# A change to a kernel

A Trainium2 kernel in raw Bass. Each change is traced through the code before it is run; then its result is given, and at the end why.

## The inputs

From the reference program:

~~~python
kernel_name = 'mk_xattn_ffn_d4_seqx_r8_3784f4'
~~~

The reference program's inputs, by name, type and shape:

~~~text
x: float32 [8, 256, 128]
ctx_1024: float32 [8, 512, 128]
fside_BxS2_0: float32 [8, 512]
mask_Bx1xSxS2_ik0: int32 [8, 1, 256, 512]
mask_BxS2_bf1: bool [8, 512]
L0_ffn_router_w: float32 [16, 128]
L0_ffn_router_b: float32 [16]
L0_ffn_w1: float32 [512, 128]
L0_ffn_b1: float32 [512]
L0_ffn_w2: float32 [128, 512]
L0_ffn_b2: float32 [128]
L1_xattn_Wv: float32 [128, 128]
L1_xattn_Wk: float32 [128, 128]
L1_xattn_Wq: float32 [128, 128]
L1_xattn_Wo: float32 [128, 128]
L1_xattn_bo: float32 [128]
L1_ffn_norm1_w: float32 [128]
L1_ffn_w1: float32 [512, 128]
L1_ffn_act_scale: float32 [1]
L1_ffn_act_bias: float32 [1]
L1_ffn_norm2_w: float32 [512]
L1_ffn_w2: float32 [128, 512]
L2_xattn_Wq: float32 [1024, 128]
L2_xattn_Wkv: float32 [2048, 128]
L2_xattn_Wout: float32 [128, 1024]
L2_xattn_b_out: float32 [128]
L2_ffn_wqkv: float32 [2, 128, 1536]
L2_ffn_q_scale: float32 [2, 64]
L2_ffn_k_scale: float32 [2, 64]
L2_ffn_wo: float32 [2, 512, 128]
L2_ffn_ln_g: float32 [2, 128]
L2_ffn_ln_b: float32 [2, 128]
L2_ffn_w1: float32 [2, 128, 682]
L2_ffn_b1: float32 [2, 682]
L2_ffn_w2: float32 [2, 341, 128]
L2_ffn_b2: float32 [2, 128]
L3_xattn_wq: float32 [128, 128]
L3_xattn_bq: float32 [128]
L3_xattn_wk: float32 [128, 128]
L3_xattn_bk: float32 [128]
L3_xattn_wv: float32 [128, 128]
L3_xattn_bv: float32 [128]
L3_xattn_wo: float32 [128, 128]
L3_xattn_bo: float32 [128]
L3_ffn_clip_x: float32 [1]
L3_ffn_clip_down: float32 [1]
L3_ffn_w_gate: float32 [352, 128]
L3_ffn_w_up: float32 [352, 128]
L3_ffn_w_down: float32 [128, 352]
~~~

## The kernel

This version passes the check below. Parts that the changes do not touch are left out, as marked.

~~~python
import numpy as np
import concourse.bass as bass
from concourse import mybir
from contextlib import ExitStack
F32 = mybir.dt.float32
BF16 = mybir.dt.bfloat16
I32 = mybir.dt.int32
U8 = mybir.dt.uint8
ACT = mybir.ActivationFunctionType
ALU = mybir.AluOpType
AX = mybir.AxisListType
P = 128
B = 8
D = 128
S = 256
KV = 512
# ... lines 17 to 26 left out
        self.sem = ctx.enter_context(nc.semaphore(name))
        self.before = 0
# ... lines 29 to 59 left out
class Machine:
    def __init__(self, nc, ctx, dram):
# ... lines 62 to 104 left out
        self.max_spread = sig("max_spread")
# ... lines 106 to 160 left out
        self.step = sig("step")
# ... lines 162 to 165 left out
        self.consts = {}
def sbuf(m, ctx, name, shape, dt=F32):
    return ctx.enter_context(m.nc.sbuf_tensor(name, shape, dt))
def psum(m, ctx, name, shape, dt=F32):
    return ctx.enter_context(m.nc.psum_tensor(name, shape, dt))
CONSTS = [("minus_half", 64), ("ident", P), ("spread4", 4 * P), ("spread2", 8 * P),
          ("ones", P), ("band", 3 * P), ("shift", P), ("last", P),
# ... lines 173 to 175 left out
def load_constants(m, ctx):
    nc, d = m.nc, m.dram
    widths = dict(CONSTS)
    c = sbuf(m, ctx, "consts", [P, sum(widths.values())])
    m.consts_bf = sbuf(m, ctx, "consts_bf", [P, sum(widths[n] for n in CONSTS_BF)], BF16)
    at = at_bf = 0
    for name, w in CONSTS:
        m.consts[name] = c[:, at:at + w]
        if name == CONSTS_BF[0]:
            m.consts_source = c[:, at:at + m.consts_bf.shape[1]]
        if name in CONSTS_BF:
            m.consts[name + "_bf"] = m.consts_bf[:, at_bf:at_bf + w]
            at_bf += w
        at += w
    with nc.Block() as block:
        @block.sync
        def _(sp):
            sp.dma_start(m.x, d["x"].rearrange("(t p) d -> p t d", p=P)).then_inc(m.loaded.sem, 16)
            sp.dma_start(c[:, 0:FIRST_CONSTS], d["consts"][:, 0:FIRST_CONSTS]).then_inc(m.loaded.sem, 16)
            sp.dma_start(c[:, FIRST_CONSTS:], d["consts"][:, FIRST_CONSTS:]).then_inc(m.tables_loaded.sem, 16)
# ... lines 196 to 212 left out
class Norm:
    def __init__(self, m, ctx, tiles, tag, buffers=2, dummies=0):
# ... lines 215 to 243 left out
    def pool(self, pool, b):
        m, half = self.m, self.tiles // 2
        for w in range(2):
            pool.wait_ge(*m.var_eps.after(2 * b + w + 1))
            pool.tensor_tensor(self.rs[:, w * half:w * half + half], self.ve[:, w * half:w * half + half],
                               m.consts["minus_half"][:, 0:half], ALU.pow).then_inc(m.row_rstd.sem, 1)
# ... lines 250 to 253 left out
def l0_cross_attention(m):
    nc, d, x, k = m.nc, m.dram, m.x, m.consts
    with ExitStack() as ctx:
        sb = lambda name, shape, dt=F32: sbuf(m, ctx, f"{name}_l0x", shape, dt)
# ... lines 258 to 266 left out
        ring = Ring([psum(m, ctx, f"ring{n}_l0x", [P, 512]) for n in range(2)], m.filled, m.drained, 0, lead=TURNS)
        first = lambda f: (0, 0, f - ring.lead)
        s_ps = [psum(m, ctx, f"s_ps{j}_l0x", [P, KV]) for j in range(TPB)]
        t_ps = [psum(m, ctx, f"t_ps{j}_l0x", [P, KV]) for j in range(TPB)]
        y_ps = [psum(m, ctx, f"y_ps{u}_l0x", [P, TPB * D]) for u in range(2)]
        with nc.Block() as block:
# ... lines 273 to 287 left out
            def _(dve):
# ... lines 289 to 294 left out
                with dve.Fori(0, PAIRS) as i:
                    for u in range(2):
                        b = 2 * i + u
                        for j in range(TPB):
                            dve.wait_ge(*m.turned.after(TPB * b + j + 1))
                            dve.tensor_copy(pT[j][:].rearrange("p c t -> p (c t)"), t_ps[j][:]).then_inc(m.turned_copied.sem, 1)
# ... lines 301 to 305 left out
                        for j in range(TPB):
                            ins = dve.scalar_tensor_tensor(out=x[:, TPB * b + j, :], in0=y_ps[u][:, j * D:(j + 1) * D],
# ... lines 308 to 332 left out
            def _(pe):
# ... lines 334 to 343 left out
                with pe.Fori(0, PAIRS) as i:
                    for u in range(2):
                        b = 2 * i + u
                        pe.wait_ge(*m.streamed[1 - u].after(32 * (i + u + 1)))
                        for j in range(TPB):
                            pe.wait_ge(*m.probs_ready.after(TPB * b + j + 1))
                            pe.wait_ge(*m.turned_copied.after(TPB * b + j - 1))
                            for c in range(CPB):
                                ins = pe.transpose(t_ps[j][:, c * P:(c + 1) * P], probs[j][:, c * P:(c + 1) * P], k["ident"])
                            ins.then_inc(m.turned.sem, 1)
                            scores(i + u, 1 - u, j)
                        pe.wait_ge(*m.pv_copied.after(b - 1))
                        for j in range(TPB):
                            pe.wait_ge(*m.turned_copied.after(TPB * b + j + 1))
                            for c in range(CPB):
                                ins = pe.matmul(y_ps[u][:, j * D:(j + 1) * D], pT[j][:, c, :], rows[:, bass.ds(CPB * b + c, 1), :],
                                                start=(c == 0), stop=(c == CPB - 1))
                        ins.then_inc(m.pv_done.sem, 1)
        norm.close(1)
        ring.close()
        for s, n in ((m.streamed[0], 32 * (PAIRS + 1)), (m.streamed[1], 32 * PAIRS), (m.zeroed, 1), (m.h_moved, B + 2),
# ... lines 365 to 370 stand in the diff
        if pe is not None:
            pe.wait_ge(*m.normed.after(4 * f + 4))
            pe.wait_ge(*ring.free(*at))
            for j in range(4):
                ins = pe.transpose(ring.bank(*at[1:])[:, j * P:(j + 1) * P], src[:, 4 * f + j, :], m.consts["ident"])
            ins.then_inc(ring.fills(*at[1:]), 1)
        if act is not None:
            act.wait_ge(*ring.full(*at))
            act.activation(dst[:, f * 512:(f + 1) * 512], ring.bank(*at[1:])[:], ACT.Copy).then_inc(ring.drains(*at[1:]), 1)
def l0_block_ffn(m):
    nc, d, x, k = m.nc, m.dram, m.x, m.consts
    pairs = m.first_pairs = FirstPairs(m)
    m.first_bits = FirstBits(m, pairs)
    keys = m.first_keys = FirstKeys(m, "l1x", biased=False)
    keys.takes(d["L1_xattn_Wk"])
    NB, TOP, HC = 16, 4, 4
    LOW, CHOSEN = -3.0e38, 3.0e38
    T, BT = B * S, 512
    STEPS, TS = T // BT, BT // P
    with ExitStack() as ctx:
        sb = lambda name, shape, dt=F32: sbuf(m, ctx, f"{name}_l0f", shape, dt)
# ... lines 392 to 406 left out
        ring = Ring([psum(m, ctx, f"ring{n}_l0f", [P, BT]) for n in range(4)], m.filled, m.drained, HC // 2, lead=TURNS + 1)
        first = lambda f: (0, 0, f - ring.lead)
        yT_ps = [psum(m, ctx, f"yT_ps{u}_l0f", [P, BT]) for u in range(2)]
        y_ps = [psum(m, ctx, f"y_ps{u}_l0f", [P, BT]) for u in range(2)]
        assert STEPS == PAIRS
        with nc.Block() as block:
# ... lines 413 to 430 left out
            def _(dve):
# ... lines 432 to 459 left out
                with dve.Fori(0, STEPS // 2) as i:
                    for u in range(2):
                        dve.wait_ge(*m.turned.after(2 * i + u + 1))
                        tiles = x[:, bass.ds(TS * (2 * i + u), TS), :]
                        dve.tensor_tensor(tiles, y_ps[u][:].rearrange("p (t d) -> p t d", d=D), tiles, ALU.add)\
# ... lines 465 to 467 left out
            def _(act):
                turn_all(m, None, act, ring, first, None, xnT)
                keys.scalar(act, [t[:] for t in y_ps])
# ... lines 471 to 486 left out
            def _(pe):
                turn_all(m, pe, None, ring, first, norm.xn[0], None)
                keys.tensor(pe, [t[:] for t in y_ps])
# ... lines 490 to 504 left out
                for w in range(2):
# ... lines 506 to 508 left out
                    for j in range(NT // 2):
                        ins = pe.transpose(bank[0:NB, j * P:(j + 1) * P], chosen[:, w * NT // 2 + j, :], k["ident_bf"])
# ... lines 511 to 513 left out
                with pe.Fori(0, STEPS) as i:
                    for c in range(HC):
                        pe.wait_ge(*ring.free(i, 0, SPREAD + c))
                        pe.matmul(ring.bank(0, SPREAD + c)[:], k["spread4_bf"][:, c * P:(c + 1) * P], chosenT[:, bass.ds(i * BT, BT)],
                                  start=True, stop=True).then_inc(ring.fills(0, SPREAD + c), 1)
                with pe.Fori(0, STEPS // 2) as i:
# ... lines 520 to 526 left out
                    for u in range(2):
# ... lines 528 to 530 left out
                        for t in range(TS):
                            ins = pe.transpose(y_ps[u][:, t * D:(t + 1) * D], yT[u][:, t * P:(t + 1) * P], k["ident"])
# ... lines 533 to 547 left out
class FirstKeys:
    STACK = [(0, 0, 0), (8, 0, 1), (16, 1, 0), (24, 1, 1), (32, 0, 2), (40, 2, 0)]
    def __init__(self, m, tag, biased):
        self.held = ExitStack()
        sb = lambda name, shape, dt=F32: sbuf(m, self.held, f"{name}_{tag}_first", shape, dt)
# ... lines 553 to 561 left out
        self.ones = sb("ones", [3, KV], BF16)
# ... lines 563 to 581 left out
    def move(self, sp):
# ... lines 583 to 586 left out
        for b in range(2):
            if b == 0:
                sp.wait_ge(*self.ones_set)
                for kT in self.kT:
                    for r in (self.ones_row, 64 + self.ones_row):
                        sp.dma_start(kT[r:r + 3, :, :], self.ones[:].unsqueeze(1).to_broadcast([3, HEADS // 2, KV]))\
# ... lines 593 to 620 left out
    def gpsimd(self, pool):
        m = self.m
        pool.memset(self.zero[:], 0.0).then_inc(m.first_keys_zeroed.sem, 1)
        pool.memset(self.ones[:], 1.0).then_inc(m.first_keys_ones.sem, 1)
# ... lines 625 to 641 left out
def pair_attention(m, tag, wq, wk, wv, wo, bo, bq=None, bk=None, bv=None, mask=None, mask_t=None, key_bias=None, follow=None):
    nc, d, x, k = m.nc, m.dram, m.x, m.consts
# ... lines 644 to 672 left out
    with ExitStack() as ctx:
        sb = lambda name, shape, dt=F32: sbuf(m, ctx, f"{name}_{tag}", shape, dt)
# ... lines 675 to 709 left out
        st_ps = [psum(m, ctx, f"st_ps{n}_{tag}", [P, 2, 512]) for n in range(2)]
        s_ps = [psum(m, ctx, f"s_ps{n}_{tag}", [P, KV]) for n in range(2)]
        pv_ps = psum(m, ctx, f"pv_ps_{tag}", [P, 512])
        misc = psum(m, ctx, f"misc_{tag}", [P, 512])
# ... lines 714 to 729 left out
        with nc.Block() as block:
            @block.sync
            def _(sp):
# ... lines 733 to 760 left out
                def set_ones(n):
                    for w in range(2):
                        if n == 2:
                            sp.dma_start(kT[n][64 * w + R1:64 * w + R2, :, :], first.ones[:].unsqueeze(1).to_broadcast([3, PP, KV]))\
                                .then_inc(m.stack_landed[n].sem, 16)
                        if biased:
                            sp.dma_start(q[n][64 * w + 48:64 * w + 51, :, :], first.ones[:, 0:S].unsqueeze(1).to_broadcast([3, PP, S]))\
# ... lines 768 to 899 left out
            def _(dve):
# ... lines 901 to 950 left out
                if bv is not None:
                    dve.wait_ge(*m.loaded.after(NLOAD))
                    dve.tensor_scalar(bv_all[:], k["ones"], bv_s[:, 0:1], None, ALU.mult).then_inc(m.ready_made.sem, 1)
# ... lines 954 to 1043 left out
            def _(pe):
                def fill(job, b, half):
# ... lines 1046 to 1065 left out
                    if job == MX:
                        pe.wait_ge(*m.max_split.after(2 * b + half + 1))
                        for j in range(TPB):
                            ins = pe.matmul(misc[0:24, j * P:(j + 1) * P], mparts[:, j].rearrange("p w r n -> p (w r n)"), k["ident_bf"],
# ... lines 1070 to 1082 left out
                def mask_scores(t, j):
# ... lines 1084 to 1088 left out
                    for w in range(2):
                        pe.matmul(st_ps[j][:, w, :], k["ident_bf"], maskT_b[b % 2][:, 2 * j:2 * j + 2, :].rearrange("p c t -> p (c t)"),
# ... lines 1091 to 1134 left out
                if bv is None:
                    pe.matmul(misc[:, 0:D], k["ones"][0:1, :], bo_s[:], start=True, stop=True).then_inc(m.bo_turned.sem, 1)
                else:
                    pe.wait_ge(*m.ready_made.after(2))
                    pe.matmul(misc[:, 0:D], k["ones"][0:1, :], bo_s[:], start=True, stop=False)
# ... lines 1140 to 1173 left out
class FirstPairs:
    def __init__(self, m):
        self.held = ExitStack()
        sb = lambda name, shape, dt=F32: sbuf(m, self.held, f"{name}_l2x_first", shape, dt)
# ... lines 1178 to 1180 left out
    def extend(self):
        sb = lambda name, shape, dt=F32: sbuf(self.m, self.held, f"{name}_l2x_first", shape, dt)
# ... lines 1183 to 1204 left out
class FirstBits:
    EPS_NORM, EPS_Q, QMAX = 1e-8, 1e-5, 127.0
# ... lines 1207 to 1226 left out
    def power(self, pool, b):
        m, cols = self.m, slice(TPB * b, TPB * (b + 1))
        pool.wait_ge(*m.out_eps.after(b + 1))
        pool.tensor_tensor(self.rs[:, cols], self.ve[:, cols], m.consts["minus_half"][:, 0:TPB], ALU.pow).then_inc(m.out_rstd.sem, 1)
    def square_power(self, pool, b):
        m, cols = self.m, slice(TPB * b, TPB * (b + 1))
        pool.wait_ge(*m.bits_squares.after(b + 1))
        pool.tensor_tensor(self.rr[:, cols], self.ms[:, cols], m.consts["minus_half"][:, 0:TPB], ALU.pow).then_inc(m.bits_powers.sem, 1)
# ... lines 1235 to 1271 left out
    def scales(self, dve, b):
# ... lines 1273 to 1278 left out
        dve.tensor_scalar(am, am, self.EPS_Q, None, ALU.max).then_inc(m.bits_step.sem, 1)
# ... lines 1280 to 1295 left out
class FirstLocal:
    SHIFT, TURN, QK, V = 0, 1, 2, 2 + 2 * TPB
    JOBS = V + TPB
    def __init__(self, m, pairs):
        NH, HD = 8, 64
        self.held = ExitStack()
        sb = lambda name, shape, dt=F32: sbuf(m, self.held, f"{name}_l2a_first", shape, dt)
# ... lines 1303 to 1315 left out
    def load(self, sp, layer):
        m, d = self.m, self.m.dram
        sp.dma_start(self.wqkv[:], d["L2_ffn_wqkv"][layer]).then_inc(m.local_loaded.sem, 16)
        for w, name in enumerate(("L2_ffn_q_scale", "L2_ffn_k_scale")):
            sp.dma_start(self.scales[:, w, :], d[name][layer].partition_broadcast(P)).then_inc(m.local_loaded.sem, 16)
    def fill(self, pe, n, out, empty):
        m, k = self.m, self.m.consts
# ... lines 1323 to 1350 left out
    def power(self, pool, j):
        m, cols = self.m, slice(j * 2 * self.NH, (j + 1) * 2 * self.NH)
        pool.wait_ge(*m.local_squares_ready.after(j + 1))
        pool.tensor_tensor(self.rn[:, cols], self.ssc[:, cols], m.consts["minus_half"][:, 0:2 * self.NH], ALU.pow).then_inc(m.local_powers.sem, 1)
    def tables(self, dve):
        m, k, HD = self.m, self.m.consts, self.HD
# ... lines 1357 to 1398 left out
def wide_attention(m):
    nc, d, x, k = m.nc, m.dram, m.x, m.consts
# ... lines 1401 to 1423 left out
    before = [(XT, 0, 0), (Q, 0, 0)]
# ... lines 1425 to 1429 left out
    with ExitStack() as ctx:
        sb = lambda name, shape, dt=F32: sbuf(m, ctx, f"{name}_l2x", shape, dt)
# ... lines 1432 to 1449 left out
        inv_rest, nothing = sb("inv_rest", [P, TPB * HEADS]), sb("nothing", [P, TPB * HEADS])
# ... lines 1451 to 1456 left out
        ring = [psum(m, ctx, f"ring{n}_l2x", [P, 512]) for n in range(RING)]
        s_ps = [psum(m, ctx, f"s_ps{n}_l2x", [P, KV]) for n in range(2)]
        t_ps = [psum(m, ctx, f"t_ps{n}_l2x", [P, KV]) for n in range(2)]
        bank = lambda job: ring[number[job] % RING]
# ... lines 1461 to 1473 left out
        with nc.Block() as block:
# ... lines 1475 to 1523 left out
            def _(dve):
# ... lines 1525 to 1605 left out
                for b in range(B):
                    for s in range(STEPS):
# ... lines 1608 to 1611 left out
                        for c in (2 * s, 2 * s + 1):
# ... lines 1613 to 1616 left out
                            dve.tensor_copy(pT[g % 2][:, hh, :, j * P:(j + 1) * P], t_ps[c % 2][:].rearrange("p (c t) -> p c t", t=P))\
# ... lines 1618 to 1680 left out
            def _(pe):
                def fill(job):
# ... lines 1683 to 1728 left out
                    if f == SUMS:
                        for j in range(TPB):
                            ins = pe.matmul(out[0:3 * HEADS, j * P:(j + 1) * P], inv_parts[:, j].rearrange("p r h -> p (r h)"), k["ident_bf"],
# ... lines 1732 to 1740 left out
                                                stop=(g == NG - 1))
                    ins.then_inc(fills(job), 1)
                def scores(b, s):
                    if s == 0 and b > 0:
                        for of in queries(b):
                            pe.wait_ge(*empty(of))
                    if (b, s) > (0, 0):
                        pe.wait_ge(*m.max_ready.after(UNITS * b + 2 * s))
                    if (b, s) == (0, 1):
                        for of in between:
                            pe.wait_ge(*empty(of))
                    for n in (2 * s, 2 * s + 1):
                        g, j, hh = unit(n)
                        rows = slice(hd * hh, hd * (hh + 1))
                        pe.matmul(s_ps[n % 2][:], q[b % 2][rows, g, j * P:(j + 1) * P], kT[b % 2][rows, g, :], start=True, stop=True)\
                            .then_inc(m.scores_ready.sem, 1)
                def turn_probs(b, s):
                    pe.wait_ge(*m.probs_ready.after(UNITS * b + 2 * s + 2))
                    for n in (2 * s, 2 * s + 1):
                        if (b, s) > (0, 0):
                            pe.wait_ge(*m.unit_copied[n % 2].after(STEPS * b + s))
# ... lines 1762 to 1767 stand in the diff
                scores(0, 0)
                for job in between:
                    fill(job)
                for b in range(B):
                    for s in range(STEPS):
                        if ahead(b, s)[0] < B:
                            scores(*ahead(b, s))
                        turn_probs(b, s)
                        for job in steps[b, s]:
                            fill(job)
                for job in behind:
                    fill(job)
        for n in range(RING):
            for s in (m.filled[n], m.drained[n]):
                s.before += len(range(n, len(jobs), RING))
        for s, n in ((m.loaded, 16), (m.step, 1), (m.ready_made, 1), (m.mask_landed[0], 16), (m.bias_loaded, 16),
                     (m.row_stats, NT), (m.row_moments, NT), (m.var_eps, 2), (m.row_rstd, 2), (m.normed, NT),
                     (m.streamed[0], 16 * (B // 2 - 1)), (m.streamed[1], 16 * (B // 2)), (m.mask_ready, B),
                     (m.bias_added, B), (m.scores_ready, UNITS * B), (m.max_ready, UNITS * B), (m.probs_ready, UNITS * B), (m.turned, UNITS * B),
                     (m.unit_copied[0], STEPS * B), (m.unit_copied[1], STEPS * B),
# ... lines 1788 to 1795 left out
class FirstQuant:
    I, QMAX = 352, 127.0
    ROWS = [min(P, 352 - c * P) for c in range(-(-352 // P))]
    NC, LAST = len(ROWS), ROWS[-1]
    def __init__(self, m):
        local, NC, I = m.local, self.NC, self.I
# ... lines 1802 to 1809 left out
        def cut(*shape):
            size = int(np.prod(shape))
            piece = m.first_pairs.wq[:, at[0]:at[0] + size]
            at[0] += size
            return piece if len(shape) == 1 else piece.rearrange("p (a b) -> p a b", b=shape[-1])
# ... lines 1815 to 1827 left out
        m, x, step = self.m, self.m.x, self.m.quant_step
# ... lines 1829 to 1850 left out
    def weights(self, dve, part):
# ... lines 1852 to 1854 left out
        step = m.quant_step
# ... lines 1856 to 1890 left out
        if part == 7 + 2 * NC:
            dve.tensor_scalar(self.diag, m.consts["ident"], dscale, None, ALU.mult).then_inc(m.quant_ready.sem, 1)
    def power(self, pool, b):
        m, cols = self.m, slice(TPB * b, TPB * (b + 1))
        pool.wait_ge(*m.out_eps.after(b + 1))
        pool.tensor_tensor(self.rs[:, cols], self.ve[:, cols], m.consts["minus_half"][:, 0:TPB], ALU.pow).then_inc(m.out_rstd.sem, 1)
# ... lines 1897 to 1908 left out
def l1_bit_ffn(m):
    nc, d, x, k = m.nc, m.dram, m.x, m.consts
    H = 512
    HC = H // P
    STEPS = 4
    TS = NT // STEPS
    EPS_NORM, EPS_Q, QMAX = FirstBits.EPS_NORM, FirstBits.EPS_Q, FirstBits.QMAX
    pairs, bits = m.first_pairs, m.first_bits
    pairs.extend()
    with ExitStack() as ctx:
        sb = lambda name, shape, dt=F32: sbuf(m, ctx, f"{name}_l1f", shape, dt)
        w, am_x = bits.w, bits.am
        wq = sb("wq", [P, 2, H], BF16)
        n2w = sb("n2w", [P, H])
        gain, offset = sb("gain", [P, 1]), sb("offset", [P, 1])
        wsum, wmean, wscale = sb("wsum", [P, 2]), sb("wmean", [P, 2]), sb("wscale", [P, 2])
        cc_x, ss, ms, rr, am, iv, qs, cc = [sb(name, [P, NT]) for name in ("cc_x", "ss", "ms", "rr", "am", "iv", "qs", "cc")]
        junk = sb("junk", [P, TS, H])
        xqT = sb("xqT", [P, NT * P], BF16)
        h, hr, hq = sb("h", [P, NT, H]), sb("hr", [P, NT, H]), sb("hq", [P, NT, H], BF16)
        hqT = sb("hqT", [P, NT, H], BF16)
# ... lines 1930 to 1936 stand in the diff
        for i in range(STEPS):
            jobs += [("hidden", TS * i + j) for j in range(TS)]
            lo = (VALUES if i < 2 else KEYS)[0] + TS * (i % 2)
            jobs += [("pairs", n) for n in range(lo, lo + TS)]
        number = {job: n for n, job in enumerate(jobs)}
        with nc.Block() as block:
            @block.sync
            def _(sp):
                for dst, src in ((n2w[:], d["L1_ffn_norm2_w"][0, :].partition_broadcast(P)),
                                 (gain[:], d["L1_ffn_act_scale"][0, :].partition_broadcast(P)),
                                 (offset[:], d["L1_ffn_act_bias"][0, :].partition_broadcast(P))):
                    sp.dma_start(dst, src).then_inc(m.loaded.sem, 16)
                pairs.sync(sp)
                sp.wait_ge(*m.first_pairs_loaded.after(48))
                pairs.sync_queries(sp)
                sp.wait_ge(*m.loaded.after(48))
            @block.gpsimd
            def _(pool):
                bits.power(pool, B - 1)
                bits.square_power(pool, B - 1)
                for i in range(STEPS):
# ... lines 1958 to 1961 left out
            def _(dve):
                def quantise_hidden(i):
# ... lines 1964 to 1969 left out
                    dve.tensor_tensor(r, r, n2w[:].unsqueeze(1).to_broadcast([P, TS, H]), ALU.mult).then_inc(m.step.sem, 1)
                    dve.wait_ge(*m.squares_summed.after(TS * (i + 1)))
                    dve.tensor_scalar(small(ms), small(ss), 1.0 / H, EPS_NORM, ALU.mult, ALU.add).then_inc(m.squares_ready.sem, 1)
# ... lines 1973 to 1978 left out
                    dve.tensor_scalar(small(am), small(am), EPS_Q, None, ALU.max).then_inc(m.step.sem, 1)
                    dve.wait_ge(*m.step.after(at + 5))
                    dve.reciprocal(small(iv), small(am)).then_inc(m.step.sem, 1)
                    dve.tensor_scalar(small(cc), small(am), 1.0 / QMAX, wmean[:, 1:2], ALU.mult, ALU.mult).then_inc(m.scales_ready.sem, 1)
                    dve.wait_ge(*m.step.after(at + 6))
                    dve.scalar_tensor_tensor(out=small(qs), in0=small(iv), scalar=QMAX, in1=small(rr), op0=ALU.mult, op1=ALU.mult).then_inc(m.step.sem, 1)
                    dve.wait_ge(*m.step.after(at + 7))
                    for j in range(TS * i, TS * (i + 1)):
                        dve.tensor_scalar(hr[:, j, :], hr[:, j, :], qs[:, j:j + 1], MAGIC, ALU.mult, ALU.add).then_inc(m.step.sem, 1)
                    dve.wait_ge(*m.step.after(at + 7 + TS))
                    dve.tensor_scalar(hq[:, rows, :], r, MAGIC, QMAX, ALU.subtract, ALU.min).then_inc(m.hidden_quantised.sem, 1)
                def add_output(i):
                    dve.wait_ge(*m.pv_done.after(i + 1))
                    dve.wait_ge(*m.scales_ready.after(2 + i + 1))
                    for j in range(TS):
                        t = TS * i + j
                        ins = dve.scalar_tensor_tensor(out=x[:, t, :], in0=y_ps[:, j * D:(j + 1) * D], scalar=cc[:, t:t + 1], in1=x[:, t, :],
                                                       op0=ALU.mult, op1=ALU.add)
                    ins.then_inc(m.x_updated.sem, 1)
                def scale_inputs(lo, hi):
                    dve.tensor_scalar(cc_x[:, lo:hi], am_x[:, lo:hi], 1.0 / QMAX, wmean[:, 0:1], ALU.mult, ALU.mult).then_inc(m.scales_ready.sem, 1)
                dve.tensor_reduce(wsum[:], w, AX.X, ALU.add, apply_absolute_value=True).then_inc(m.ready_made.sem, 1)
                bits.scales(dve, B - 2)
# ... lines 2002 to 2008 stand in the diff
                for n in range(2):
                    dve.tensor_scalar(w[:, n, :], w[:, n, :], wscale[:, n:n + 1], MAGIC, ALU.mult, ALU.add).then_inc(m.step.sem, 1)
                dve.wait_ge(*m.step.after(4))
                dve.tensor_scalar(w, w, MAGIC, 1.0, ALU.subtract, ALU.min).then_inc(m.step.sem, 1)
                dve.wait_ge(*m.step.after(5))
                dve.tensor_scalar(wq[:], w, -1.0, None, ALU.max).then_inc(m.ready_made.sem, 1)
                scale_inputs(0, 2 * TPB * 3)
                bits.round(dve, B - 2)
                for offset_of in (6, 7, 8, 10, 12):
                    bits.vector(dve, B - 1, offset_of)
                bits.scales(dve, B - 1)
                bits.round(dve, B - 1)
                scale_inputs(2 * TPB * 3, NT)
                dve.wait_ge(*m.loaded.after(48))
                quantise_hidden(0)
                for i in range(1, STEPS):
                    quantise_hidden(i)
                    add_output(i - 1)
                add_output(STEPS - 1)
                dve.wait_ge(*m.x_updated.after(STEPS))
            @block.scalar
            def _(act):
                def copy_inputs(f):
                    act.wait_ge(*m.x_turned.after(f + 1))
                    act.activation(xqT[:, f * 512:(f + 1) * 512], t_ps[f % 2][:, 0:256].bitcast(BF16), ACT.Copy).then_inc(m.turned_copied.sem, 1)
# ... lines 2034 to 2060 left out
                def copy_hidden(i):
                    for u in range(2):
                        act.wait_ge(*m.turned.after(2 * i + u + 1))
                        act.activation(hqT[:, TS * i + 2 * u:TS * i + 2 * u + 2, :].rearrange("p t n -> p (t n)"), t_ps[u][:].bitcast(BF16), ACT.Copy)\
# ... lines 2065 to 2082 left out
            def _(pe):
                def turn_inputs(f):
# ... lines 2085 to 2087 left out
                    for j in range(TS):
                        ins = pe.transpose(t_ps[f % 2][:].bitcast(BF16)[:, j * P:(j + 1) * P], bits.xq[:, TS * f + j, :], k["ident_bf"])
# ... lines 2090 to 2105 left out
                        pairs.product(pe, jobs[n][1], ring[n % TS][:]).then_inc(m.filled[n % TS].sem, 1)
                def turn_hidden(i):
                    pe.wait_ge(*m.hidden_quantised.after(i + 1))
                    for u in range(2):
                        pe.wait_ge(*m.turned_copied.after(2 * i + u + 3))
                        for j in range(2):
                            for c in range(HC):
                                ins = pe.transpose(t_ps[u][:].bitcast(BF16)[:, (j * HC + c) * P:(j * HC + c + 1) * P],
                                                   hq[:, TS * i + 2 * u + j, c * P:(c + 1) * P], k["ident_bf"])
                        ins.then_inc(m.turned.sem, 1)
                def output(i):
                    if i:
                        pe.wait_ge(*m.x_updated.after(i))
                    for u in range(2):
                        pe.wait_ge(*m.turned_copied.after(4 + 2 * i + u + 1))
                        for j in range(2):
                            t = 2 * u + j
                            for c in range(HC):
                                ins = pe.matmul(y_ps[:, t * D:(t + 1) * D], hqT[:, TS * i + t, c * P:(c + 1) * P],
                                                wq[:, 1, c * D:(c + 1) * D], start=(c == 0), stop=(c == HC - 1))
                    ins.then_inc(m.pv_done.sem, 1)
# ... lines 2127 to 2150 stand in the diff
        bits.close()
        for s, n in ((m.loaded, 48), (m.ready_made, 2), (m.max_spread, 1), (m.step, SETUP + ROW_STEPS * STEPS),
                     (m.squares_ready, STEPS), (m.powers_ready, STEPS), (m.scales_ready, 2 + STEPS),
                     (m.squares_summed, NT), (m.h_squared, STEPS), (m.hidden_quantised, STEPS), (m.x_turned, 4), (m.turned, 2 * STEPS),
                     (m.turned_copied, 4 + 2 * STEPS), (m.pv_done, STEPS), (m.x_updated, STEPS)):
            s.before += n
        for s in m.filled[0:TS] + m.drained[0:TS]:
            s.before += len(jobs) // TS
def shift_tokens(m, pe, dve, act, ring, first, hb):
    x, k = m.x, m.consts
    half, tiles = D // 2, NT // 2
    if dve is not None:
        dve.tensor_copy(hb[:, :, 0:half], x[:, :, 0:half]).then_inc(m.unshifted.sem, 1)
    for w in range(2):
        at = first(w)
        bank = ring.bank(*at[1:])[:].rearrange("p (t e) -> p t e", e=half)
        if pe is not None:
            pe.wait_ge(*ring.free(*at))
            pe.matmul(bank, k["shift"], x[:, tiles * w:tiles * (w + 1), half:D], start=True, stop=False)
            pe.matmul(bank[:, 1:tiles:2, :], k["last"], x[:, tiles * w:tiles * (w + 1):2, half:D], start=False, stop=True)\
                .then_inc(ring.fills(*at[1:]), 1)
# ... lines 2172 to 2174 left out
def local_attention(m, layer):
    nc, d, x, k = m.nc, m.dram, m.x, m.consts
# ... lines 2177 to 2202 left out
    with ExitStack() as ctx:
        sb = lambda name, shape, dt=F32: sbuf(m, ctx, f"{name}_l2a{layer}", shape, dt)
# ... lines 2205 to 2215 left out
        inv, inv_rest, nothing = [sb(n, [P, TPB * NH]) for n in ("inv", "inv_rest", "nothing")]
# ... lines 2217 to 2222 left out
        ring = Ring([psum(m, ctx, f"ring{n}_l2a{layer}", [P, 512]) for n in range(RING)], m.filled, m.drained, PER,
# ... lines 2224 to 2226 left out
        s_ps = [psum(m, ctx, f"s_ps{n}_l2a{layer}", [P, 512]) for n in range(DEEP)]
        t_ps = [psum(m, ctx, f"t_ps{n}_l2a{layer}", [P, 512]) for n in range(2)]
# ... lines 2229 to 2242 left out
        with nc.Block() as block:
            @block.sync
            def _(sp):
                sp.dma_start(wo[:], d["L2_ffn_wo"][layer].rearrange("(g p) n -> p g n", p=P)).then_inc(m.loaded.sem, 16)
                if layer == 1:
# ... lines 2248 to 2290 left out
            def _(dve):
# ... lines 2292 to 2347 left out
                def attend(i, u, left=2):
                    b = 2 * i + u
                    at = lambda f: turn(i, u, f)
                    for s in range(STEPS):
# ... lines 2352 to 2357 left out
                        dve.tensor_copy(pT[s % 2][:, 0].rearrange("p c t -> p (c t)"), t_ps[0][:, 0:BAND]).then_inc(m.unit_copied[0].sem, 1)
# ... lines 2359 to 2382 left out
            def _(act):
# ... lines 2384 to 2442 left out
                def attend(i, u, left=2):
                    b = 2 * i + u
                    for s in range(STEPS):
                        act.wait_ge(*ring.full(*group_before(i, u, s)))
                        act.wait_ge(*m.turned.after(NH * b + 2 * s + 2))
                        act.activation(pT[s % 2][:, 1].rearrange("p c t -> p (c t)"), t_ps[1][:, 0:BAND], ACT.Copy).then_inc(m.unit_copied[1].sem, 1)
# ... lines 2449 to 2466 left out
            def _(pe):
                def fill(i, u, f, at, prepares=None, unused=False):
# ... lines 2469 to 2494 left out
                    elif f == SUMS:
                        pe.wait_ge(*m.inv_split.after(b + 1))
                        pe.wait_ge(*ring.free(*at))
                        for j in range(TPB):
                            ins = pe.matmul(bank[0:3 * HEADS, j * P:(j + 1) * P], inv_parts[:, j].rearrange("p r h -> p (r h)"), k["ident_bf"],
# ... lines 2500 to 2512 left out
                                ins = pe.matmul(bank[:, j * D:(j + 1) * D], o[1 - u][:, g, j * P:(j + 1) * P], wo[:, g, :], start=(g == 0),
                                                stop=(g == NG - 1))
                    else:
                        of, g = (1 - u, NG - 1) if f == LAST else (u, f - GROUP)
                        for copied in m.unit_copied:
                            pe.wait_ge(*copied.after(STEPS * b + (0 if f == LAST else g + 1)))
                        pe.wait_ge(*ring.free(*at))
                        for c in range(TPB):
                            for hh in range(2):
                                rows = slice(HD * hh, HD * (hh + 1))
                                vc = v[of][:, c, (2 * g + hh) * HD:(2 * g + hh + 1) * HD]
                                if c == 0:
                                    ins = pe.matmul(bank[rows, 0:S], vc, pT[g % 2][:, hh, 0:2, :].rearrange("p c t -> p (c t)"),
                                                    start=True, stop=False)
                                else:
                                    ins = pe.matmul(bank[rows, P:S], vc, pT[g % 2][:, hh, 2, :], start=False, stop=True)
                    ins.then_inc(ring.fills(*at[1:]), 1)
                def scores(i, u, g):
                    halves = [(s_ps[hh], slice(HD * hh, HD * (hh + 1))) for hh in range(2)]
                    for out, rows in halves:
# ... lines 2533 to 2538 stand in the diff
                    pe.wait_ge(*ring.empty(*prepared(0, f)))
                scores(0, 0, 0)
                for w in range(SHIFTS):
                    at, tiles = shifted(w), of_rest(w)
                    pe.wait_ge(*ring.free(*at))
                    out = ring.bank(*at[1:])[:, 0:REST // 2 * D // 2].rearrange("p (t e) -> p t e", e=D // 2)
                    pe.matmul(out, k["shift"], x[:, tiles, D // 2:D], start=True, stop=False)
                    pe.matmul(out[:, 1:REST // 2:2, :], k["last"], x[:, tiles.start:tiles.stop:2, D // 2:D], start=False, stop=True)\
                        .then_inc(ring.fills(*at[1:]), 1)
                pe.wait_ge(*m.unshifted.after(1))
                for w in range(SHIFTS):
                    pe.wait_ge(*ring.empty(*shifted(w)))
                for f in range(TURNS):
                    at = turned(f)
                    pe.wait_ge(*ring.free(*at))
                    for j in range(4):
                        ins = pe.transpose(ring.bank(*at[1:])[:, j * P:(j + 1) * P], hb[:, 2 * TPB + 4 * f + j, :], k["ident"])
                    ins.then_inc(ring.fills(*at[1:]), 1)
                pe.wait_ge(*m.loaded.after(16))
                pe.wait_ge(*m.zeroed.after(10))
                pe.wait_ge(*m.ready_made.after(2))
                def attend(i, u, left=2):
                    b = 2 * i + u
                    for s in range(STEPS):
# ... lines 2563 to 2569 left out
                        for n in (2 * s, 2 * s + 1):
                            pe.wait_ge(*m.unit_copied[n % 2].after(STEPS * b + s))
                            for c in range(3):
                                ins = pe.transpose(t_ps[n % 2][:, c * P:(c + 1) * P], probs[n % (2 * DEEP)][:, c * P:(c + 1) * P], k["ident"])
# ... lines 2574 to 2592 left out
def gelu_ffn(m, layer, total=None):
    nc, d, x, k = m.nc, m.dram, m.x, m.consts
    keys = m.first_keys if layer == 0 else None
    if keys:
        keys.takes(d["L3_xattn_wk"], d["L3_xattn_bk"], d["time_bias"])
    local = m.local if layer == 0 else None
# ... lines 2599 to 2601 left out
    T, BT = B * S, 512
# ... lines 2603 to 2605 left out
    with ExitStack() as ctx:
        sb = lambda name, shape, dt=F32: sbuf(m, ctx, f"{name}_l2f{layer}", shape, dt)
# ... lines 2608 to 2619 left out
        ring = [psum(m, ctx, f"ring{n}_l2f{layer}", [P, BT]) for n in range(RING)]
        turn_ps = [psum(m, ctx, f"turn_ps{u}_l2f{layer}", [P, BT]) for u in range(2)]
        y_ps = [psum(m, ctx, f"y_ps{u}_l2f{layer}", [P, BT]) for u in range(2)]
# ... lines 2623 to 2631 left out
        bank = lambda n: ring[n % RING]
# ... lines 2633 to 2639 left out
        with nc.Block() as block:
            @block.sync
            def _(sp):
                sp.dma_start(w1[:], d["L2_ffn_w1"][layer]).then_inc(m.loaded.sem, 16)
                for dst, src in ((lg, d["L2_ffn_ln_g"]), (lb, d["L2_ffn_ln_b"])):
                    sp.dma_start(dst[:], src[layer].rearrange("(p o) -> p o", o=1)).then_inc(m.loaded.sem, 16)
                for c, r in enumerate(ROWS):
                    for w in range(2):
                        lo = w * HID + c * P
                        sp.dma_start(b1[0:r, w, c:c + 1], d["L2_ffn_b1"][layer, lo:lo + r].rearrange("(p o) -> p o", o=1))\
                            .then_inc(m.loaded.sem, 16)
                sp.dma_start(b2[:], d["L2_ffn_b2"][layer].partition_broadcast(P)).then_inc(m.bias_loaded.sem, 16)
                for c, r in enumerate(ROWS):
                    sp.dma_start(w2[0:r, c, :], d["L2_ffn_w2"][layer, c * P:c * P + r, :]).then_inc(m.qk_loaded.sem, 16)
# ... lines 2654 to 2668 left out
            def _(dve):
# ... lines 2670 to 2693 left out
                def add_output(i):
                    dve.wait_ge(*m.bias_added.after(i + 1))
                    dve.wait_ge(*m.pv_done.after(i + 1))
                    dve.tensor_tensor(x[:, tiles(i), :], y_ps[i % 2][:].rearrange("p (t d) -> p t d", d=D), x[:, tiles(i), :], ALU.add)\
# ... lines 2698 to 2736 left out
            def _(act):
                def copy_turned(i):
                    act.wait_ge(*m.x_turned.after(i + 1))
                    act.activation(hT[:, cols(i)], turn_ps[i % 2][:], ACT.Identity, bias=lb[:, 0:1], scale=lg[:, 0:1])\
# ... lines 2741 to 2760 left out
                for i in range(NB):
# ... lines 2762 to 2769 left out
                    if keys and i == 0:
                        keys.scalar(act, [t[:] for t in y_ps])
            @block.tensor
            def _(pe):
                def turn(i):
# ... lines 2775 to 2777 left out
                    for j in range(TB):
                        ins = pe.transpose(turn_ps[i % 2][:, j * P:(j + 1) * P], hn[:, TB * i + j, :], k["ident"])
# ... lines 2780 to 2783 left out
                        pe.wait_ge(*m.turned_copied.after(i + 1))
                    for w, lo in ((0, HID), (1, 0)):
                        n = number(i, c, w)
                        pe.wait_ge(*free(n))
                        pe.matmul(bank(n)[0:r, :], w1[:, lo + c * P:lo + c * P + r], hT[:, cols(i)], start=True, stop=True).then_inc(fills(n), 1)
                def output(i):
                    for c in range(NC):
                        pe.wait_ge(*empty(number(i, c, 1)))
                    if i >= 2:
                        pe.wait_ge(*m.x_updated.after(i - 1))
                    if i == 0:
                        pe.wait_ge(*m.qk_loaded.after(16 * NC))
                        if keys:
                            pe.wait_ge(*m.first_keys_copied.after(2))
                    for t in range(TB):
                        for c, r in enumerate(ROWS):
                            ins = pe.matmul(y_ps[i % 2][:, t * D:(t + 1) * D], prod[0:r, c, (TB * i + t) * P:(TB * i + t + 1) * P], w2[0:r, c, :],
                                            start=(c == 0), stop=(c == NC - 1))
                    ins.then_inc(m.pv_done.sem, 1)
                for i in range(NB):
# ... lines 2804 to 2809 stand in the diff
                    for n in behind.get((i, c), ()):
                        at = index[LOCAL, n]
                        if n == local.SHIFT:
                            pe.wait_ge(*m.x_updated.after(1))
                        pe.wait_ge(*free(at))
                        local.fill(pe, n, bank(at), empty_local).then_inc(fills(at), 1)
                for i in range(NB):
                    hidden(i, 0)
                    fill_local(i, 0)
                    hidden(i, 1)
                    fill_local(i, 1)
                    if i + 1 < NB:
                        turn(i + 1)
                    hidden(i, 2)
                    fill_local(i, 2)
                    if keys and i == 0:
                        keys.tensor(pe, [t[:] for t in y_ps])
# ... lines 2827 to 2832 stand in the diff
            local.close()
        for n in range(RING):
            for s in (m.filled[n], m.drained[n]):
                s.before += len(range(n, len(jobs), RING))
        for s, n in ((m.loaded, 16 * (3 + 2 * NC)), (m.bias_loaded, 16), (m.qk_loaded, 16 * NC), (m.unshifted, NB), (m.row_stats, NT),
                     (m.row_moments, NT), (m.var_eps, NB), (m.row_rstd, NB), (m.normed, NT), (m.x_turned, NB), (m.turned_copied, NB),
                     (m.bias_added, NB), (m.pv_done, NB), (m.x_updated, NB), (m.step, NB if total is not None else 0)):
            s.before += n
def l2_local_transformer(m):
    x = m.x
    m.first_keys = FirstKeys(m, "l3x", biased=True)
    m.x, m.y_padded = m.local.y, m.local.y_padded
    for layer in range(2):
        local_attention(m, layer)
        gelu_ffn(m, layer, total=x if layer == 1 else None)
    m.x = x
def l3_quantised_ffn(m):
    nc, d, x, k = m.nc, m.dram, m.x, m.consts
    quant = m.first_quant
    I, ROWS, NC, LAST, QMAX = quant.I, quant.ROWS, quant.NC, quant.LAST, quant.QMAX
    T, BT = B * S, 512
    NB, TB = T // BT, BT // P
    with ExitStack() as ctx:
        sb = lambda name, shape, dt=F32: sbuf(m, ctx, f"{name}_l3f", shape, dt)
# ... lines 2857 to 2866 left out
        g_ps = [psum(m, ctx, f"g_ps{c}_l3f", [P, BT]) for c in range(NC)]
        u_ps = [psum(m, ctx, f"u_ps{c}_l3f", [P, BT]) for c in range(NC)]
        y_ps = [psum(m, ctx, f"y_ps{u}_l3f", [P, BT]) for u in range(2)]
        w_bank, wd_bank, d_bank, max_banks = g_ps[0], g_ps[1], g_ps[2], (y_ps[1], y_ps[0])
        SCALED = 10
        with nc.Block() as block:
# ... lines 2873 to 2881 left out
            def _(dve):
                def find_scale(n, src, at):
# ... lines 2884 to 2886 left out
                    dve.wait_ge(*m.max_spread.after(n + 1))
# ... lines 2888 to 2916 left out
                def add_output(n):
# ... lines 2918 to 2921 left out
                    dve.tensor_tensor(part[u][:], y_ps[u][:].rearrange("p (t d) -> p t d", d=D),
# ... lines 2923 to 2949 left out
            def _(act):
                act.activation(sig[:], quant.clips, ACT.Sigmoid).then_inc(m.act_step.sem, 1)
                act.activation(hT[LAST:P, :, NC - 1, :], k["ones"][LAST:P, 0:1].unsqueeze(1).to_broadcast([P - LAST, NB, BT]), ACT.Copy, scale=0.0)\
# ... lines 2953 to 2963 left out
                def copy_turned(n):
                    act.wait_ge(*m.x_turned.after(n + 1))
                    act.activation(xqT[:, n * BT:(n + 1) * BT], y_ps[n % 2][:, 0:BT // 2].bitcast(BF16), ACT.Copy)\
# ... lines 2967 to 2984 left out
            def _(pe):
                bank = w_bank[:, 0:I].bitcast(BF16)
                for n in range(2):
                    for c, r in enumerate(ROWS):
                        ins = pe.transpose(bank[:, n * I + c * P:n * I + c * P + r], quant.wq[0:r, n, c, :], k["ident_bf"][0:r, 0:r])
                ins.then_inc(m.turned.sem, 1)
                bank = wd_bank[:, 0:NC * D // 2].bitcast(BF16)
                for c, r in enumerate(ROWS):
                    ins = pe.transpose(bank[0:r, c * D:(c + 1) * D], quant.wdq[:, c * P:c * P + r], k["ident_bf"])
                ins.then_inc(m.turned.sem, 1)
                def spread_max(n):
# ... lines 2996 to 2998 left out
                    pe.matmul(max_banks[n][:, P:P + 1], k["ones"][0:1, :], peak[0:1, n:n + 1], start=True, stop=True)\
                        .then_inc(m.max_spread.sem, 1)
                def turn(n):
# ... lines 3002 to 3004 left out
                    bank = y_ps[n % 2][:, 0:BT // 2].bitcast(BF16)
                    for j in range(TB):
                        ins = pe.transpose(bank[:, j * P:(j + 1) * P], xq[:, TB * n + j, :], k["ident_bf"])
# ... lines 3008 to 3023 left out
                pe.matmul(d_bank[:, 0:D], k["ones"], quant.diag, start=True, stop=True)
                pe.wait_ge(*m.turned_copied.after(3 + NB))
                spread_max(1)
                for n in range(NB):
# ... lines 3028 to 3031 left out
                    for t in range(TB):
                        for c, r in enumerate(ROWS):
                            ins = pe.matmul(y_ps[u][:, t * D:(t + 1) * D], hq[0:r, n, c, t * P:(t + 1) * P],
                                            wdT[0:r, c, :], start=(c == 0), stop=(c == NC - 1))
                    ins.then_inc(m.pv_done.sem, 1)
        for s, n in ((m.loaded, 16 * NB), (m.step, SCALED + 3), (m.act_step, 2), (m.zeroed, 1), (m.turned, 2), (m.turned_copied, 3 + NB),
                     (m.row_max, 2), (m.max_turned, 2), (m.max_found, 2), (m.max_spread, 2), (m.x_quantised, NB),
# ... lines 3039 to 3053 left out
def shape_constants():
# ... lines 3055 to 3057 left out
    c["ones"] = np.ones((P, P), f)
# ... lines 3059 to 3080 left out
    sign = np.concatenate([-np.ones(32, f), np.ones(32, f)])
# ... lines 3082 to 3092 left out
def lay_out(inputs):
# ... lines 3094 to 3096 left out
    ctx = np.concatenate([i["ctx_1024"], np.zeros((AHEAD, KV, D), np.float32)]).reshape(-1, D)
# ... lines 3098 to 3118 left out
    a["consts"] = shape_constants()
    return {n: np.ascontiguousarray(v) for n, v in a.items()}
def kernel(**inputs):
# ... lines 3122 to 3125 left out
    dram = {n: nc.dram_tensor(f"in_{n}", v.shape, mybir.dt.from_np(v.dtype), kind="ExternalInput").ap()
# ... lines 3127 to 3131 left out
~~~

## The check

Each version is built for the chip and then run in the instruction-level simulator with its race detector on. The run must end, and the outputs must be finite and agree with the reference within bounds. A version can fail by a data race, a semaphore race, a deadlock, NaN or inf, wrong values, a read of memory that it has not written, or a refusal by the build. The simulator fills memory that was never written with NaN and refuses most reads of bytes that still belong to an earlier tile.

## Change 1, to the kernel above

~~~diff
--- before.py
+++ after.py
@@ -365,6 +365,10 @@
                      (m.scores_ready, NT + TPB), (m.max_ready, NT + TPB), (m.probs_ready, NT + TPB), (m.turned, NT),
                      (m.turned_copied, NT), (m.sums_inverted, B), (m.pv_done, B), (m.pv_copied, B)):
             s.before += n
+def stay_awake(m, pe, out, n):
+    k = m.consts
+    for i in range(n):
+        pe.matmul(out, k["ident_bf"], k["spread4_bf"][:, 0:out.shape[1]], start=(i == 0), stop=(i == n - 1))
 def turn_all(m, pe, act, ring, first, src, dst, at0=0):
     for f in range(NT // 4):
         at = first(at0 + f)
@@ -1762,6 +1766,7 @@
                         for c in range(CPB):
                             ins = pe.transpose(t_ps[n % 2][:, c * P:(c + 1) * P], probs[n % 4][:, c * P:(c + 1) * P], k["ident"])
                         ins.then_inc(m.turned.sem, 1)
+                stay_awake(m, pe, t_ps[1][:], 5)
                 for job in before:
                     fill(job)
                 pe.wait_ge(*empty((Q, 0, 0)))
@@ -1930,7 +1935,7 @@
         ring = [psum(m, ctx, f"ring{j}_l1f", [P, H]) for j in range(TS)]
         t_ps = [psum(m, ctx, f"t_ps{j}_l1f", [P, 512]) for j in range(2)]
         y_ps = psum(m, ctx, "y_ps_l1f", [P, TS * D])
-        w_ps = psum(m, ctx, "w_ps_l1f", [P, 2])
+        w_ps = psum(m, ctx, "w_ps_l1f", [P, 512])
         SETUP, ROW_STEPS = 5, 7 + TS
         VALUES, KEYS = (pairs.JOBS // 2, pairs.JOBS), (0, pairs.JOBS // 2)
         jobs = []
@@ -2002,7 +2007,7 @@
                 for offset_of in (0, 1, 2, 3):
                     bits.vector(dve, B - 1, offset_of)
                 dve.wait_ge(*m.max_spread.after(1))
-                dve.tensor_scalar(wmean[:], w_ps[:], 1.0 / (H * D), EPS_Q, ALU.mult, ALU.max).then_inc(m.step.sem, 1)
+                dve.tensor_scalar(wmean[:], w_ps[:, 0:2], 1.0 / (H * D), EPS_Q, ALU.mult, ALU.max).then_inc(m.step.sem, 1)
                 dve.wait_ge(*m.step.after(1))
                 dve.reciprocal(wscale[:], wmean[:]).then_inc(m.step.sem, 1)
                 dve.wait_ge(*m.step.after(2))
@@ -2127,24 +2132,29 @@
                 turn_inputs(0)
                 turn_inputs(1)
                 pe.wait_ge(*m.ready_made.after(1))
-                pe.matmul(w_ps[:], k["ones"], wsum[:], start=True, stop=True).then_inc(m.max_spread.sem, 1)
+                pe.matmul(w_ps[:, 0:2], k["ones"], wsum[:], start=True, stop=True).then_inc(m.max_spread.sem, 1)
+                idle = w_ps[:, 128:512]
+                stay_awake(m, pe, y_ps[:], 7)
                 pe.wait_ge(*m.ready_made.after(2))
                 hidden(0)
                 project_pairs(0)
                 turn_inputs(2)
                 turn_inputs(3)
                 hidden(1)
+                stay_awake(m, pe, idle, 16)
                 turn_hidden(0)
                 project_pairs(1)
                 hidden(2)
                 output(0)
                 turn_hidden(1)
                 project_pairs(2)
+                stay_awake(m, pe, idle, 10)
                 hidden(3)
                 output(1)
                 turn_hidden(2)
                 project_pairs(3)
                 output(2)
+                stay_awake(m, pe, idle, 16)
                 turn_hidden(3)
                 output(3)
         pairs.close()
@@ -2533,6 +2543,7 @@
                         pe.matmul(out[:, 0:P], q[u][rows, g, 0:P], kT[u][rows, g, 0:P], start=True, stop=True)
                     for out, rows in halves:
                         pe.matmul(out[:, TILES[1]], q[u][rows, g, P:S], kT[u][rows, g, 64:S], start=True, stop=True).then_inc(m.scores_ready.sem, 1)
+                stay_awake(m, pe, t_ps[0][:], 6 * layer)
                 for b, f in AHEAD_OF_LOOP:
                     fill(-1, 1, f, prepared(b, f), prepares=b)
                 for f in range(TURN, V):
@@ -2804,6 +2815,7 @@
                     out = bank(i)[:, 0:TB * half].rearrange("p (t e) -> p t e", e=half)
                     pe.matmul(out, k["shift"], x[:, tiles(i), half:D], start=True, stop=False)
                     pe.matmul(out[:, 1:TB:2, :], k["last"], x[:, TB * i:TB * (i + 1):2, half:D], start=False, stop=True).then_inc(fills(i), 1)
+                stay_awake(m, pe, y_ps[1][:], 8)
                 turn(0)
                 pe.wait_ge(*m.loaded.after(16 * (3 + 2 * NC)))
                 def fill_local(i, c):
@@ -2827,6 +2839,7 @@
                     if i > 0:
                         output(i - 1)
                 output(NB - 1)
+                stay_awake(m, pe, turn_ps[0][:], 8)
         if keys:
             keys.close()
         if local:
~~~

### Trace

1. The hunks in order.
 - H1 adds `stay_awake(m, pe, out, n)`: `n` matmuls, stationary `ident_bf`, moving `spread4_bf[:, 0:width]`, no wait, no increment.
 - H2, `wide_attention`: 5 of them into `t_ps[1][:]`, before the `before` jobs.
 - H3, `l1_bit_ffn`: `w_ps` grows from `[P, 2]` to `[P, 512]`.
 - H4: the DVE mean reads `w_ps[:, 0:2]`.
 - H5: the ones matmul writes `w_ps[:, 0:2]`; 7 matmuls go into `y_ps[:]`; 16, 10 and 16 go into `idle = w_ps[:, 128:512]`.
 - H6, `local_attention`: `6 * layer` into `t_ps[0][:]`.
 - H7, `gelu_ffn`: 8 into `y_ps[1][:]` before `turn(0)`.
 - H8, `gelu_ffn`: 8 into `turn_ps[0][:]` after `output(NB - 1)`.

2. Operands of the helper. `ident` is P = 128 wide and `spread4` is `4 * P` = 512 wide. Output widths are 512 (`t_ps`, `y_ps`, `turn_ps`) and 384 (`idle`), so the moving slice stays within 512 columns. Both operands are BF16 in SBUF, and the output is F32 in PSUM. The Trainium skill's PSUM page allows 512 fp32 columns in one bank; 384 columns from column 128 end at 512, inside the same bank. Legal.

3. Who writes those constants? They sit in `m.consts_bf`, allocated by `load_constants` on the caller's context. `l0_block_ffn` already multiplies with `k["spread4_bf"]`, and `l3_quantised_ffn`, after all the new sites, still transposes with `k["ident_bf"]`. The tensor is one allocation, so both slices are alive at every new site. No new name is introduced.

4. Flags. With n = 5, i = 0 has start and i = 4 has stop; middle trips have neither. Each call opens and closes its own group. With `layer` = 0, `6 * layer` = 0 and nothing is issued; with 1, six. A start clears written-bits for the whole bank, so the question at each site is whether another accumulation is half done in that bank.

5. PSUM space in `l1_bit_ffn`. `H` = 512, B * S / P = 16 tiles, `TS` = 4. Ring: 4 × 2048 = 8192 bytes; `t_ps`: 2 × 2048 = 4096; `y_ps`: 4 × 128 × 4 = 2048; `w_ps`: 512 × 4 = 2048. The sum is 16384 bytes, exactly the 16 KiB of a partition. Does anything else hold PSUM? The printed `FirstPairs`, `FirstKeys`, `FirstBits` allocations are SBUF; `pairs.product` is handed a ring bank. The sum fits, with nothing to spare.

6. Can `idle` meet the DVE read of `w_ps`? DVE reads `w_ps[:, 0:2]` with `.then_inc(m.step.sem, 1)`, then waits `m.step.after(1)`, continues through `after(5)` and only then issues `wq[:]` with `ready_made` as its second increment. PE waits `m.ready_made.after(2)` before `hidden(0)`, and the first `idle` call follows `hidden(1)`. The read has therefore completed before any `idle` write. The second and third calls come later. No printed reader returns to `w_ps`. This matters because different columns of one bank would still collide.

7. What runs while DVE reads `w_ps`? The seven matmuls into `y_ps[:]`. They are issued right behind the ones matmul, whose completion sets `max_spread`. DVE may read `w_ps` while PE writes `y_ps`. By the sizes in step 5 each fills one 2 KiB bank, so these are separate banks. Before this change a two-column `w_ps` did not itself fill a bank; now it does. No collision.

8. Does the `y_ps` filler disturb results? `output(0)` is the first real writer. For each t it starts at c = 0, adds c = 1..3 and stops, on columns `t * D`. DVE reads `y_ps` only after `m.pv_done.after(1)`, set by the last matmul of `output(0)`. The PE completes matmuls in program order by the skill's TensorE page, so the filler has landed and been overwritten. Start at c = 0 overwrites the 128 columns; filler data does not survive in any of the 512 columns.

9. Do the `idle` calls split an open group elsewhere? They stand between complete calls such as `hidden(1)` and `turn_hidden(0)`. Their bank is `w_ps` alone, and its one real group is `start=True, stop=True`. No other partial sum is cleared.

10. `wide_attention`, `t_ps[1]`. PE fills it with transposes in `turn_probs`, which increment `m.turned`; the printed DVE reader copies `t_ps[c % 2]` after that. The five fillers precede every transpose on the same in-order engine. First trip: unit 1 rewrites columns `c * P` for c in `range(CPB)`, with CPB * 128 = KV = 512 matching the full-width copy. No filler value reaches `pT`.

11. The fillers have no wait: can an earlier phase still be reading that bank? This is the sharper suspicion, since PSUM tensors are reallocated per phase. The code relies on block ends for this: in `local_attention` the sync engine begins with `sp.dma_start(wo[:], ...)` into freshly allocated SBUF without a wait, and in `l3_quantised_ffn` PE begins with transposes into `w_bank` without a wait. Blocks also finish pending work where needed: `dve.wait_ge(*m.x_updated.after(STEPS))` closes the DVE stream of `l1_bit_ffn`, covering its last `y_ps` reads. Filler writes need the same boundary and no more. The block-end code itself is not printed.

12. `local_attention`, layer 1, `t_ps[0]`. DVE reads `t_ps[0][:, 0:BAND]` and ACT reads `t_ps[1]`. Writers in `attend` are transposes over c = 0..2, columns 0..383, after the fillers. The previous phase is `gelu_ffn` layer 0, separated by the boundary of step 11. `scores(0, 0, 0)` uses `s_ps`, another bank.

13. `gelu_ffn`, `y_ps[1]`. First uses afterwards are `keys.tensor(pe, ...)` in layer 0 and `output(1)`. `keys.scalar` runs on ACT and reads what `keys.tensor` filled; its semaphore lines are left out, but it cannot read usefully before PE fills the bank, and fillers precede that fill in PE order. DVE reads `y_ps[1]` after `pv_done.after(2)`. `output(1)` writes four t slices, each starting at c = 0, so all 512 columns are replaced.

14. `gelu_ffn`, `turn_ps[0]` at the end. NB = 2048 / 512 = 4; ACT reads `turn_ps[i % 2]` in `copy_turned(i)`, so bank 0 is read for i = 0 and 2. PE waits `m.turned_copied.after(i + 1)` inside `hidden`; for i = 3 that is after(4), which covers copy 2 and copy 3. `output(3)` comes later, then the fillers. No ACT read is in flight.

15. These last eight carry no increment. Could the next phase see them in flight? A later PE write to the bank is in order behind them, and its increment implies their completion. Printed ACT and DVE accesses to PSUM wait for PE fills. No printed line has another engine touch a bank first. The case closes on the printed lines.

16. Semaphore totals. `stay_awake` increments nothing, and `max_spread`, `step` and `ready_made` keep their counts: (m.max_spread, 1) still matches one ones matmul. No closing total needs a change, and no wait was added that could block.

17. Weighing. The riskiest access is `idle`, sharing the `w_ps` bank with a DVE read; `pe.wait_ge(*m.ready_made.after(2))` closes it. The remaining doubt is the unprinted block boundary for unguarded first writes and trailing ones, which other unguarded first accesses in the passing code already need. The full eight banks of `l1_bit_ffn` also fit. The forecast is that the version passes.

Verdict before the run: it passes the check (chance of passing: 90 in 100).

### Result

The version passed the check. It also gave the right result on a Trainium2 chip.

## Why change 1 passed

A near version failed with a data race:

~~~text
PsumBankConflict: PSUM bank conflict (core 0): DVE READ(w_ps_l1f) and the earlier PE WRITE(w_ps_l1f) both use PSUM bank 7, partitions 0-31, and nothing orders them: the earlier instruction is PE instruction #2021 and engine DVE is only synchronized with PE instructions through #2012.
Prior Instruction I-6294 :  PE Matmult out=[dt.float32@w_ps_l1f_set+128:[[512, 128], [1, 384]]] in=[dt.bfloat16@consts_bf_set+128:[[1664, 128], [1, 384]], dt.bfloat16@consts_bf_set:[[1664, 128], [1, 128]]] start_tensor_calc=False stop_tensor_calc=True tile_size=(128, 128) tile_position=(0, 0) 
[cut]
~~~

From that version to this one:

~~~diff
--- before.py
+++ after.py
@@ -2135,5 +2135,5 @@
                 pe.matmul(w_ps[:, 0:2], k["ones"], wsum[:], start=True, stop=True).then_inc(m.max_spread.sem, 1)
                 idle = w_ps[:, 128:512]
-                stay_awake(m, pe, idle, 9)
+                stay_awake(m, pe, y_ps[:], 7)
                 pe.wait_ge(*m.ready_made.after(2))
                 hidden(0)
~~~

The weakest place is the DVE read of `w_ps[:, 0:2]` for `wmean`. It waits only for `m.max_spread.after(1)`, which the ones matmul increments, so any PE write issued behind that matmul and before PE's wait on `m.ready_made.after(2)` can overlap the read.

The near version put `stay_awake(m, pe, idle, 9)` there, with `idle = w_ps[:, 128:512]`. The message names a PE write at `w_ps_l1f_set+128`, 384 columns wide, in bank 7. DVE was synchronised with PE only through #2012 and the write is #2021, nine later, which fits the ones matmul followed by the nine fillers. The columns are disjoint from 0:2. The PSUM page of the Trainium skill still counts two engines in one bank and quadrant as a collision, whatever the columns, and the message applies the same rule.

Here `stay_awake(m, pe, y_ps[:], 7)` writes another full bank: the eight tensors of 2048 bytes fill 16384 bytes. No printed engine reads `y_ps` until `pv_done.after(1)`, and `output(0)` starts each column group at `c == 0`, so filler values are overwritten.

The later `idle` calls stand behind `pe.wait_ge(*m.ready_made.after(2))`. DVE sends that second increment only after the `step` waits that begin with the `wmean` instruction, so its read is finished by then.

The trace in hindsight. The forecast was right. Step 7 decided it, together with step 6: fillers that may overlap the `wmean` read go to `y_ps`, and those into `idle` come after `ready_made.after(2)`. The near run confirms the hazard that step 6 named, that different columns of one bank still collide. Step 17 ranks the `idle` access as riskiest but gives only the closing wait, not the `y_ps` target that step 7 supplies.

Steps 11 and 12 rested on an unprinted block boundary, step 15 on the printed lines alone, step 13 on unprinted lines of `keys.scalar`, and step 5 on allocations partly left out. The pass settles those doubts for the simulator, and the message's bank 7 for `w_ps_l1f` fits the eight-bank sum.

To carry over. When filler matmuls are added behind a matmul whose result another engine reads, check that they target a different PSUM bank or quadrant, or that a wait or a barrier proves the read finished; disjoint columns of the same bank and quadrant are not enough.
